# A change to a kernel

A Trainium2 kernel in raw Bass. Each change is traced through the code before it is run; then its result is given, and at the end why.

## The inputs

The reference program's inputs, by name, type and shape:

~~~text
L0_attn_embeddings: float32 [8, 512, 128]
L0_attn_Wq: float32 [16, 128, 8]
L0_attn_bq: float32 [16, 8]
L0_attn_Wk: float32 [16, 128, 8]
L0_attn_bk: float32 [16, 8]
L0_attn_Wv: float32 [16, 128, 8]
L0_attn_bv: float32 [16, 8]
L0_attn_Wo: float32 [128, 128]
L0_attn_bo: float32 [128]
L0_ffn_gate_w: float32 [8, 128]
L0_ffn_gate_b: float32 [8]
L0_ffn_w1: float32 [8, 128, 176]
L0_ffn_b1: float32 [8, 176]
L0_ffn_w3: float32 [8, 128, 176]
L0_ffn_b3: float32 [8, 176]
L0_ffn_w2: float32 [8, 176, 128]
L0_ffn_b2: float32 [8, 128]
L0_ffn_sw1: float32 [128, 176]
L0_ffn_sb1: float32 [176]
L0_ffn_sw3: float32 [128, 176]
L0_ffn_sb3: float32 [176]
L0_ffn_sw2: float32 [176, 128]
L0_ffn_sb2: float32 [128]
L0_c: float32 [8, 128]
L0_wmod: float32 [128, 768]
L1_attn_W_qkv: float32 [128, 384]
L1_attn_b_qkv: float32 [384]
L1_attn_W_proj: float32 [128, 128]
L1_attn_b_proj: float32 [128]
L1_ffn_W_fc: float32 [512, 128]
L1_ffn_W_proj: float32 [128, 512]
L1_c: float32 [8, 128]
L1_wmod: float32 [128, 768]
~~~

## The kernel

This version passes the check below. Parts that the changes do not touch are left out, as marked.

~~~python
from contextlib import ExitStack
import concourse.bass as bass
from concourse import mybir
F32 = mybir.dt.float32
F32R = mybir.dt.float32r
BF16 = mybir.dt.bfloat16
U32 = mybir.dt.uint32
ALU = mybir.AluOpType
ACT = mybir.ActivationFunctionType
AX = mybir.AxisListType
P = 128
NBATCH, SEQ, D = 8, 512, 128
HEADS, DK = 16, 8
# ... lines 14 to 16 left out
EPS = 1e-5
EXPERTS, HID = 8, 176
ROUTE_STEPS = 14
ALL_EXP = EXPERTS + 1
SHARED = -(-HID // P)
ROUTED = EXPERTS * HID // P
HTILES = SHARED + ROUTED
HPAD = HTILES * P
HID_END = HID - P
RW_AT = 64
# ... lines 27 to 33 stand in the diff
CH_SA, CH_CA, CH_GA, CH_SB, CH_CB, CH_GB = range(6)
Q_PARTS = (0, 0, 1, 1, 0, 2)
K_PARTS = (0, 1, 0, 1, 2, 0)
ROWS_H = 64
ROWS_M = 62
R_SHIFT = 62
ALIBI_SHIFT = 40.0
DENS = 1
VW = 32
def offsets(*widths):
# ... lines 44 to 52 left out
def experts_of(j):
    cuts = sorted({j * P, (j + 1) * P} | {e * HID for e in range(EXPERTS) if j * P < e * HID < (j + 1) * P})
    return [(a // HID, a - j * P, z - j * P) for a, z in zip(cuts, cuts[1:])]
# ... lines 56 to 61 left out
def semaphores(nc, ctx, phase, names):
    return {n: ctx.enter_context(nc.semaphore(f"{phase}_{n}")) for n in names.split()}
# ... lines 64 to 67 left out
def setup_phase(nc, dram, sb):
    x, ident = sb["x"], sb["ident"]
    with ExitStack() as ctx:
        def tile(name, shape, dt=F32):
            return ctx.enter_context(nc.sbuf_tensor(name, shape, dt))
        cT = tile("cT", [P, 2, NBATCH])
        half = tile("c_tanh", [P, 2, NBATCH])
# ... lines 75 to 80 left out
        ps = ctx.enter_context(nc.psum_tensor("setup_ps", [P, 3, 512], F32))
        fb = ctx.enter_context(nc.psum_tensor("setup_front", [P, 4, 512], F32))
        s = semaphores(nc, ctx, "su", "c x0 wmod columns load zero ident tanh sil mm mods scaled chain vp bop")
        front = sb["at"][0]
        s["apart"] = sb["apart"]
        block = ctx.enter_context(nc.Block())
        @block.sync
        def _(sp):
# ... lines 89 to 98 left out
            sp.dma_start(sb["rows"][:], dram["rows"].partition_broadcast(P)).then_inc(s["load"], 16)
# ... lines 100 to 103 left out
            sp.wait_ge(s["load"], 16)
        @block.gpsimd
        def _(g):
# ... lines 107 to 117 left out
            g.wait_ge(front["s_read"], 2)
            front_split(g, sb, front, "q", 0)
        @block.scalar
        def _(a):
            a.wait_ge(s["c"], 16)
            nc.scalar.activation(half[:], cT[:], ACT.Tanh, scale=0.5).then_inc(s["tanh"], 1)
# ... lines 124 to 135 left out
        def _(t):
# ... lines 137 to 159 left out
            t.wait_ge(front["s_read"], 1)
# ... lines 161 to 171 left out
        def _(v):
# ... lines 173 to 182 left out
            v.scalar_tensor_tensor(sil2[:], half[:], 1.0, cT[:], ALU.add, ALU.mult).then_inc(s["chain"], 1)
# ... lines 184 to 207 left out
            v.wait_ge(s["load"], 16)
# ... lines 209 to 213 left out
            v.wait_ge(front["s_read"], 3)
            v.wait_ge(front["r"], 1)
            v.tensor_tensor(full[:], full[:], parts["k0"][:], ALU.subtract).then_inc(front["r"], 1)
# ... lines 217 to 221 left out
            v.tensor_tensor(parts["k2"][:], full[:], parts["k1"][:], ALU.subtract).then_inc(front["p2"], 1)
# ... lines 223 to 226 left out
def finish_gather(sp, sb, s, b):
    sp.wait_ge(s["oev"], GROUPS * (b + 1))
    if b > 0:
        sp.wait_ge(s["ctx"], b)
# ... lines 231 to 247 left out
def finish_context(v, sb, s, b):
    v.wait_ge(s["gath"], 16 * (b + 1))
    v.wait_ge(s["dden"], 16 * GROUP * (b + 1))
    v.tensor_tensor(sb["ctxT"][:], sb["ctxN"][:], sb["denB"][:], ALU.mult).then_inc(s["ctx"], 1)
# ... lines 252 to 260 left out
def finish_project(pe, sb, s, b, bank):
    pe.wait_ge(s["ctx"], b + 1)
    pe.wait_ge(s["wog"], 2 * (b + 1))
    for t in range(TILES):
        last = pe.matmul(bank[:, t * P:(t + 1) * P], sb["ctxT"][:, t * P:(t + 1) * P], sb["wog"][:],
                         start=True, stop=True)
    return last
def finish_add(v, sb, s, b, bank):
    xb = sb["x"][:, b * SEQ:(b + 1) * SEQ]
    v.tensor_tensor(xb, xb, bank, ALU.add).then_inc(s["xup"], 1)
# ... lines 271 to 274 left out
        last = v.bn_stats(sb["st"][:, t, :], sb["x"][:, n * SEQ + t * P:n * SEQ + (t + 1) * P])
# ... lines 276 to 279 left out
        last = v.bn_aggr(sb["mv"][:, t, :], sb["st"][:, t, :])
# ... lines 281 to 290 left out
        last = p.tensor_scalar(sb["xn"][:, t, :], sb["x"][:, n * SEQ + t * P:n * SEQ + (t + 1) * P],
                               sb["nmean"][:, t:t + 1], sb["rstd"][:, t:t + 1], ALU.add, ALU.mult)
# ... lines 293 to 296 left out
        last = pe.transpose(out[:, t * P:(t + 1) * P], sb["xn"][:, t, :], sb["ident"][:])
    last.then_inc(s["s_fill"], 1)
def front_project(pe, sb, s, layer, which, out):
    w, hT = sb[f"wqkv{layer}"], sb["hT"]
    if which == "v":
        for t in range(TILES):
            last = pe.matmul(out[:, t * P:(t + 1) * P], hT[:, t * P:(t + 1) * P], w[:, 2 * D:3 * D],
                             start=True, stop=True)
    else:
        last = pe.matmul(out, w[:, 0:D] if which == "q" else w[:, D:2 * D], hT[:], start=True, stop=True)
    last.then_inc(s["s_fill"], 1)
def front_hT(nc, sb, s, layer, n, src):
    nc.scalar.activation(sb["hT"][:], src, ACT.Identity, bias=sb["mods"][:, layer, 0, n:n + 1],
                         scale=sb["mods"][:, layer, 1, n:n + 1]).then_inc(s["s_read"], 1)
def front_qk(nc, sb, s, layer, which, src):
# ... lines 312 to 314 left out
    nc.scalar.activation(sb["full"][which][:], src, ACT.Identity, bias=bias).then_inc(s["s_read"], 1)
def front_v(nc, sb, s, n, src):
    nc.scalar.activation(sb["VP"][:, n % 2, :, :, 0::VW // DK], src.rearrange("p (t h d) -> p t h d", t=TILES, h=HEADS),
                         ACT.Copy).then_inc(s["s_read"], 1)
def front_split(p, sb, s, which, n):
    full, parts = sb["full"][which], sb["parts"]
    k = 2 * n + (1 if which == "q" else 2)
    p.tensor_tensor(full[:], full[:], parts[f"{which}0"][:], ALU.subtract).then_inc(s["r"], 1)
# ... lines 323 to 325 left out
    p.tensor_tensor(parts[f"{which}2"][:], full[:], parts[f"{which}1"][:], ALU.subtract).then_inc(s["p2"], 1)
def front_rows(sp, dram, sb, layer, half, sem):
    for r in range(2):
        sp.dma_start(sb["QP"][6 + r::DK, half], dram[f"spareq{layer}"][r]).then_inc(sem, 16)
        sp.dma_start(sb["KP"][6 + r::DK, half], dram[f"sparek{layer}"][r]).then_inc(sem, 16)
def front_stack(sp, sb, s, which, n, read, parts=(0, 1, 2)):
    k = 2 * n + (1 + which)
    for part in parts:
        if part == 0:
            sp.wait_ge(s["s_read"], read)
# ... lines 336 to 343 left out
def lead_scores(pe, sb, s, m, out):
# ... lines 345 to 350 left out
    else:
        pe.wait_ge(s["m_read"], m)
    for c in range(2):
        p0 = ROWS_H * c
        last = pe.matmul(out[:, c, :], sb["QP"][p0:p0 + ROWS_M, 0, 2 * G + a, qt * P:(qt + 1) * P],
                         sb["KP"][p0:p0 + ROWS_M, 0, 2 * G + a, :], start=True, stop=True)
    last.then_inc(s["m_fill"], 1)
def lead_reduce(v, sb, s, m, src):
    G, t = divmod(m, 2 * TILES)
    v.wait_ge(s["m_fill"], m + 1)
    v.tensor_reduce(sb["mx"][:, G % 2, :, t % 2, t // 2], src, AX.X, ALU.max).then_inc(s["m_read"], 1)
def group_shifts(p, sb, s, G, shift):
# ... lines 363 to 367 left out
    p.tensor_tensor(nmx[:, G % 2, 1, :], nm32[:, G % 2, :], nmx[:, G % 2, 0, :], ALU.subtract).then_inc(s["nmx"], 1)
# ... lines 369 to 373 left out
def scaled_values(p, sb, s, n, read):
    p.wait_ge(s["s_read"], read)
    cols = sb["VD"][:, n % 2, :, :, 0::VW // DK]
    p.tensor_tensor(cols, sb["VP"][:, n % 2, 0:TILES - 1, :, 0::VW // DK],
                    sb["decay"][:].unsqueeze(1).unsqueeze(3).to_broadcast([P, TILES - 1, HEADS, DK]),
                    ALU.mult).then_inc(s["vd"], 1)
def attention_phase(nc, dram, sb, layer):
    causal = layer == 0
# ... lines 382 to 384 left out
    with ExitStack() as ctx:
        def tile(name, shape, dt=F32):
            return ctx.enter_context(nc.sbuf_tensor(f"{ph}_{name}", shape, dt))
        if causal:
            E0 = tile("E0", [P, 2, GROUP, SEQ])
            E13 = tile("E13", [P, 2, GROUP, SEQ])
            E2 = tile("E2", [P, 2, 2, SEQ])
            maskq, maskk = sb["maskq"], sb["maskk"]
        else:
            E = tile("E", [P, TILES, GROUP, SEQ])
            VD, factor, decay = sb["VD"], sb["factor"], sb["decay"]
        mx, nm32, nmx, nrow = (sb[n] for n in ("mx", "nm32", "nmx", "nrow"))
        def bank(name, n=1):
            return ctx.enter_context(nc.psum_tensor(f"{ph}_{name}", [P, n, 512], F32))
        Mb, Sb, Ob = bank("Mb", 4), bank("Sb", 3), bank("Ob")
        s = sb["attention"] = sb["at"][layer]
        ex, spk = sb["ex"], sb["sp"]
        pk = [s["stackedq"], s["stackedk"]]
        mrow = [s[f"rows{g}"] for g in range(GROUPS)]
        block = ctx.enter_context(nc.Block())
        last_b = NBATCH - 1
        ALLG = NBATCH * GROUPS
        BPG = 6 if causal else 8
        LEAD = 11 if causal else LEAD1
        START = -LEAD if causal else 0
        BPB = BPG * GROUPS
        BEATS = BPB * NBATCH
# ... lines 412 to 421 left out
        END = BEATS + OEV_AT - BPG + 1
        NEXT_FILLS = {(6, 16): "eln", (6, 20): "elog", (7, 10): "erw"} if causal else {(6, 20): "sln"}
# ... lines 424 to 428 left out
        def slots_S(beat):
            if not 0 <= beat < BEATS:
# ... lines 431 to 457 left out
        s_slot, m_slot = {}, {}
        for name in (("ln", 0), ("q", 0), ("k", 0), ("v", 0)):
            s_slot[name] = len(s_slot)
        if not causal:
            s_slot[("max", 0)] = len(s_slot)
            for m in range(LEAD):
                m_slot[("max",) + divmod(m, BPG)] = m
        for beat in range(START, END):
            for name in slots_S(beat) + fills(beat):
                s_slot[name] = len(s_slot)
            if m_of(beat) is not None:
                m_slot[("max",) + m_of(beat)] = len(m_slot)
            if out_of(beat) is not None:
                m_slot[("out", out_of(beat))] = len(m_slot)
        def done_S(b):
            G = GROUPS * (b + 1) - 1
            return s_slot[("exp", G, BPG - 1, 1)] + 1
        @block.tensor
        def _(pe):
            def open_S(name):
                n = s_slot[name]
                if n >= 3:
                    pe.wait_ge(s["s_read"], n - 2)
                return Sb[:, n % 3, :]
            def open_M(name):
                n = m_slot[name]
                if n >= 2:
                    pe.wait_ge(s["m_read"], n - 1)
                return Mb[:, 2 * (n % 2):2 * (n % 2) + 2, :]
# ... lines 487 to 489 left out
            def project(which, n):
                out = open_S((which, n))
                pe.wait_ge(s["s_read"], s_slot[("ln", n)] + 1)
# ... lines 493 to 498 left out
            def max_score(G, t):
# ... lines 500 to 517 left out
                elif t < 4:
                    qt = 3 - t // 2
                    for c in range(2):
                        rows = slice(ROWS_H * c, ROWS_H * (c + 1))
# ... lines 522 to 525 left out
                else:
                    qt = 5 - t
                    w = (qt + 1) * P
                    for c in range(2):
                        rows = slice(ROWS_H * c, ROWS_H * (c + 1))
# ... lines 531 to 556 left out
            def weights_of(b, G, kt, i, lo):
                h = GROUP * (G % GROUPS) + i
                if not causal and lo >= (kt + 1) * P:
                    return VD[:, b % 2, kt, h, :]
                return VP[:, b % 2, kt, h, :]
            def values(G, off):
                b = G // GROUPS
                for kt, lo, hi in CHUNKS[off]:
                    pe.wait_ge(s["diag"], UNITS * G + UNIT_OF[kt] + 1)
                    if kt == 0 and lo == 0:
                        if G > 0:
                            pe.wait_ge(s["oev"], G)
                        if G % GROUPS == 0:
                            pe.wait_ge(s["s_read"], s_slot[("v", b)] + 1)
# ... lines 571 to 573 left out
                    spans = [(lo, cut), (cut, hi)] if not causal and lo < cut < hi else [(lo, hi)]
                    for q0, q1 in spans:
                        for i in range(GROUP):
# ... lines 577 to 586 left out
                            last = pe.matmul(Ob[VW * i:VW * (i + 1), 0, q0:q1], weights_of(b, G, kt, i, q0), moving,
                                             start=(kt == 0 and q0 == 0), stop=False, skip_group_check=True)
                    last.then_inc(s["pv"], 1)
            def start_spikes():
                out = open_S(("sln", 0))
                pe.wait_ge(spk["norm"], 1)
# ... lines 593 to 595 left out
            def start_experts(name):
                out = open_S((name, 0))
                if name == "eln":
                    pe.wait_ge(ex["norm"], 1)
                    for t in range(TILES):
                        last = pe.transpose(out[:, t * P:(t + 1) * P], sb["xn"][:, t, :], sb["ident"][:])
                elif name == "elog":
                    pe.wait_ge(s["s_read"], s_slot[("eln", 0)] + 1)
                    for t in range(TILES):
                        last = pe.matmul(out[:, t * EXPERTS:(t + 1) * EXPERTS], sb["hT"][:, t * P:(t + 1) * P],
                                         sb["gate_w"][:], start=True, stop=True)
                else:
                    pe.wait_ge(ex["ch"], ROUTE_STEPS)
# ... lines 609 to 614 left out
            for beat in range(START, END):
# ... lines 616 to 625 left out
                for G, off in zip(*chunks(beat)):
                    values(G, off)
                for name in fills(beat):
                    if name[0] == "max":
                        if not causal:
                            max_T(name[1])
                    elif name[0] == "ln":
                        norm_T(name[1])
                    elif name[0][0] == "e":
                        start_experts(name[0])
                    elif name[0] == "sln":
                        start_spikes()
                    else:
# ... lines 639 to 644 stand in the diff
                n = s_slot[name]
                a.wait_ge(s["s_fill"], n + 1)
                return Sb[:, n % 3, :]
            def read_hT(n):
                src = filled(("ln", n))
                front_hT(nc, sb, s, layer, n, src)
            def read_qk(which, n):
                src = filled((which, n))
                if n > 0:
# ... lines 654 to 660 left out
            def shift_rows(G):
# ... lines 662 to 664 left out
                nc.scalar.activation(nrow[:, G % 2, :], src[0:32, 0:P // 2].bitcast(BF16), ACT.Copy)\
                  .then_inc(s["s_read"], 1)
            def exp(G, t, c):
# ... lines 668 to 678 left out
                nc.scalar.activation(dst, src, ACT.Exp).then_inc(s["s_read"], 1)
            def start_spikes():
                src = filled(("sln", 0))
                nc.scalar.activation(sb["hT"][:], src, ACT.Identity, bias=sb["mods"][:, 1, 2, 0:1],
                                     scale=sb["mods"][:, 1, 3, 0:1]).then_inc(s["s_read"], 1)
            def start_experts(name):
                src = filled((name, 0))
                if name == "eln":
                    nc.scalar.activation(sb["hT"][:], src, ACT.Identity, bias=sb["mods"][:, 0, 2, 0:1],
                                         scale=sb["mods"][:, 0, 3, 0:1]).then_inc(s["s_read"], 1)
                elif name == "elog":
                    nc.scalar.activation(sb["route"]["raw"][:], src[:, 0:TILES * EXPERTS].rearrange("p (t e) -> p t e", t=TILES),
                                         ACT.Copy).then_inc(s["s_read"], 1)
                else:
                    a.wait_ge(ex["zero"], 1)
                    nc.scalar.activation(sb["hs"][RW_AT:RW_AT + ALL_EXP, 0, 1, :], src[0:ALL_EXP, :], ACT.Copy)\
                      .then_inc(s["s_read"], 1)
            def read_O(G):
# ... lines 697 to 701 left out
                nc.scalar.activation(Oev[:, g, :], Ob[:, 0, :], ACT.Copy).then_inc(s["oev"], 1)
            for beat in range(START, END):
# ... lines 704 to 712 left out
                if causal and beat % BPB == 12 and 1 <= beat // BPB <= 3:
                    w, src = ((sb["w_raw"]["w1"], "w1"), (sb["w_raw"]["w3"], "w3"), (sb["w2"], "w2"))[beat // BPB - 1]
                    a.dma_start(w[:], dram[src]).then_inc(sb["experts_loaded"], 16)
                if causal and divmod(beat, BPB) == (4, 12):
                    a.wait_ge(sb["experts_loaded"], 48)
                    nc.scalar.activation(sb["hi"]["w3"][:], sb["w_raw"]["w3"][:], ACT.Copy).then_inc(ex["hi3"], 1)
                if causal and divmod(beat, BPB) == (7, 1):
                    route_exp(nc, a, sb, ex, 0)
                for name in fills(beat):
# ... lines 722 to 730 left out
                    elif name[0] == "sln":
# ... lines 732 to 735 left out
        def _(v):
            def reduce_max(G, t):
                n = m_slot[("max", G, t)]
# ... lines 739 to 741 left out
                src = Mb[:, 2 * (n % 2):2 * (n % 2) + 2, :]
                if not causal:
                    v.tensor_reduce(mx[:, G % 2, :, t % 2, t // 2], src, AX.X, ALU.max).then_inc(s["m_read"], 1)
                elif t < 4:
                    qt = 3 - t // 2
                    v.tensor_reduce(mx[:, G % 2, :, t % 2, qt], src[:, :, 0:(qt + 1) * P], AX.X, ALU.max)\
                     .then_inc(s["m_read"], 1)
                else:
                    qt = 5 - t
                    v.tensor_reduce(mx[:, G % 2, :, :, qt],
                                    src[:, :, 0:2 * (qt + 1) * P].rearrange("p c (a w) -> p c a w", a=2),
                                    AX.X, ALU.max).then_inc(s["m_read"], 1)
            def add_out(b):
                n = m_slot[("out", b)]
                v.wait_ge(s["m_fill"], n + 1)
                finish_add(v, sb, s, b, Mb[:, 2 * (n % 2), :])
                v.wait_ge(s["xup"], b + 1)
                v.sem_inc(s["m_read"], 1)
            for beat in range(START, END):
# ... lines 761 to 771 left out
                        v.wait_ge(sb["x_rest"], 16)
                    front_stats(v, sb, s, n + 2)
                if at == LN_AT - 6 and 2 <= n + 2 <= last_b:
                    front_aggregate(v, sb, s, n + 2)
                if causal and (n, at) == (4, 3):
                    v.wait_ge(sb["experts_loaded"], 48)
                    v.tensor_scalar(sb["hi"]["w1"][:], sb["w_raw"]["w1"][:], 1.0, None, ALU.mult).then_inc(ex["hi1"], 1)
                if causal and (n, at) == (4, 15):
                    v.wait_ge(ex["hi1"], 1)
                    v.tensor_tensor(sb["lo"]["w1"][:], sb["w_raw"]["w1"][:], sb["hi"]["w1"][:].bitcast(F32), ALU.subtract)\
# ... lines 782 to 788 stand in the diff
                    v.wait_ge(s["s_fill"], s_slot[("ln", last_b)] + 1)
                    expert_normalise(v, sb, ex, 0)
                if causal and (n, at) == (6, 23):
                    v.wait_ge(s["s_read"], s_slot[("elog", 0)] + 1)
                    route_shift(v, sb, ex, 0, sb["route"]["raw"][:])
                if causal and (n, at) == (7, 3):
                    route_softmax(v, sb, ex, 0)
                if causal and (n, at) == (7, 5):
                    route_top(v, sb, ex, 0)
                if causal and (n, at) == (7, 7):
                    route_weights(v, sb, ex, 0)
                if not causal and (n, at) == (6, 12):
                    v.wait_ge(s["norm"], NBATCH)
                    spike_stats(v, sb, spk, 0)
                if not causal and (n, at) == (6, 16):
                    v.wait_ge(s["s_fill"], s_slot[("ln", last_b)] + 1)
                    spike_normalise(v, sb, spk, 0)
                if not causal and (n, at) == (7, 2):
                    spike_stats(v, sb, spk, 1)
                if not causal and (n, at) == (7, 6):
                    v.wait_ge(s["s_fill"], s_slot[("sln", 0)] + 1)
                    spike_normalise(v, sb, spk, 1)
                if at == RECIP_AT and 1 <= n <= last_b:
                    finish_recip(v, sb, s, n - 1)
                if not causal and (n, at) == (1, CTX_AT):
                    v.wait_ge(ex["xup"], NBATCH)
# ... lines 815 to 817 left out
        def _(p):
            def normalise(n):
                if n > 0:
                    p.wait_ge(s["s_fill"], s_slot[("ln", n - 1)] + 1)
                front_normalise(p, sb, s, n)
            def split(which, n):
                p.wait_ge(s["s_read"], s_slot[(which, n)] + 1)
                front_split(p, sb, s, which, n)
            def shifts(G):
                p.wait_ge(s["m_read"], m_slot[("max", G, BPG - 1)] + 1)
                if G >= 2:
                    p.wait_ge(s["s_fill"], s_slot[("max", G - 2)] + 1)
                group_shifts(p, sb, s, G, SHIFT)
            def decayed(n):
                scaled_values(p, sb, s, n, s_slot[("v", n)] + 1)
            def diagonal(G, u):
                if not causal:
                    p.wait_ge(s["s_read"], s_slot[("exp", G, 2 * u + 1, 1)] + 1)
# ... lines 836 to 840 left out
                p.wait_ge(s["s_read"], s_slot[("exp", G, 2 * u + 1, 1)] + 1)
# ... lines 842 to 851 left out
            for beat in range(START, END + 2):
# ... lines 853 to 863 left out
                if not causal and beat == 0:
                    xb = sb["x"][:, last_b * SEQ:]
                    p.wait_ge(ex["t1"], NBATCH)
                    p.tensor_tensor(xb, xb, sb["ctxT"][:], ALU.add).then_inc(ex["xup"], 1)
# ... lines 868 to 879 left out
                if not causal and (n, at) in ((6, 13), (7, 3)):
                    spike_powers(p, sb, spk, n - 6)
                if causal and (n, at) == (6, 6):
                    p.memset(sb["hs"][:, :, 1, :], 0.0).then_inc(ex["zero"], 1)
                if causal and (n, at) == (6, 12):
                    expert_powers(p, sb, ex, 0)
                if causal and (n, at) == (6, 18):
                    p.wait_ge(s["s_read"], s_slot[("eln", 0)] + 1)
                    expert_split(p, sb, ex, 0, sb["h_hi0"][:], sb["h_lo0"][:])
# ... lines 889 to 895 left out
        def _(sp):
            def stack(n, which):
                if n >= 2:
                    sp.wait_ge(s["s_fill"], done_S(n - 2))
                front_stack(sp, sb, s, which, n, s_slot[("qk"[which], n)] + 1)
            def send_rows(G):
                sp.wait_ge(s["s_read"], s_slot[("max", G)] + 1)
# ... lines 903 to 908 left out
            for b in range(NBATCH):
# ... lines 910 to 923 left out
                if b == 0 and not causal:
                    for name in ("wfc", "wproj"):
                        sp.dma_start(sb[name][:], dram[name]).then_inc(spk["load"], 16)
# ... lines 927 to 941 left out
            if causal:
                sp.wait_ge(s["s_read"], s_slot[("erw", 0)] + 1)
                sp.dma_start(sb["rw_dram"][0], sb["hs"][RW_AT:RW_AT + EXPERTS, 0, 1, :]).then_inc(ex["rwd"], 16)
# ... lines 945 to 947 left out
        last = v.bn_stats(r["st"][:, t, :], sb["x"][:, bn * SEQ + t * P:bn * SEQ + (t + 1) * P])
# ... lines 949 to 951 left out
        last = v.bn_aggr(r["mv"][:, t, :], r["st"][:, t, :])
# ... lines 953 to 958 left out
def expert_normalise(v, sb, s, bn):
    v.wait_ge(s["rstd"], bn + 1)
    for t in range(TILES):
        last = v.tensor_scalar(sb["xn"][:, t, :], sb["x"][:, bn * SEQ + t * P:bn * SEQ + (t + 1) * P],
                               sb["route"]["mv"][:, t, 0:1], sb["route"]["rstd"][:, t:t + 1], ALU.subtract, ALU.mult)
    last.then_inc(s["norm"], 1)
def expert_split(p, sb, s, bn, h_hi, h_lo):
    p.tensor_scalar(h_hi, sb["hT"][:], 1.0, 0.0, ALU.mult, ALU.add).then_inc(s["hhi"], 1)
    p.wait_ge(s["hhi"], bn + 1)
    p.tensor_tensor(h_lo, sb["hT"][:], h_hi.bitcast(F32), ALU.subtract).then_inc(s["hlo"], 1)
# ... lines 969 to 971 left out
def route_shift(v, sb, s, bn, logits):
# ... lines 973 to 976 left out
    route_step(v, s, bn, 2, v.tensor_tensor(r["lg"][:], logits, each(r["top"][:], EXPERTS), ALU.subtract))
def route_exp(nc, a, sb, s, bn):
    a.wait_ge(s["ch"], ROUTE_STEPS * bn + 2)
    nc.scalar.activation(sb["route"]["ex"][:], sb["route"]["lg"][:], ACT.Exp).then_inc(s["exp"], 1)
def route_softmax(v, sb, s, bn):
    r = sb["route"]
    v.wait_ge(s["exp"], bn + 1)
    route_step(v, s, bn, 3, v.tensor_reduce(r["sm"][:], r["ex"][:], AX.X, ALU.add))
    route_step(v, s, bn, 4, v.reciprocal(r["rs"][:], r["sm"][:]))
    route_step(v, s, bn, 5, v.tensor_tensor(r["sc"][:], r["ex"][:], each(r["rs"][:], EXPERTS), ALU.mult))
# ... lines 987 to 990 left out
        last = v.max(r["m8"][:, t, :], r["bi"][:, t, :])
    route_step(v, s, bn, 7, last)
    for t in range(TILES):
        last = v.max_index(r["i8"][:, t, :], r["m8"][:, t, :], r["bi"][:, t, :])
    route_step(v, s, bn, 8, last)
def route_weights(v, sb, s, bn):
    r = sb["route"]
    def chosen(k):
        return r["i8f"][:, :, k:k + 1].to_broadcast([P, TILES, EXPERTS])
    numbers = both(sb["iota8"][:], TILES)
    route_step(v, s, bn, 9, v.tensor_copy(r["i8f"][:], r["i8"][:]))
    route_step(v, s, bn, 10, v.tensor_tensor(r["k1"][:], numbers, chosen(0), ALU.is_equal))
    route_step(v, s, bn, 11, v.tensor_tensor(r["k2"][:], numbers, chosen(1), ALU.is_equal))
# ... lines 1004 to 1009 stand in the diff
    with ExitStack() as ctx:
        def tile(name, shape, dt=F32):
            return ctx.enter_context(nc.sbuf_tensor(f"ex_{name}", shape, dt))
        hi, lo, w2, hs, rw = sb["hi"], sb["lo"], sb["w2"], sb["hs"], sb["route"]["rw"]
        xn, hT = sb["xn"], sb["hT"]
        h_hi = [sb["h_hi0"], tile("h_hi1", [P, SEQ], F32R)]
        h_lo = [sb["h_lo0"], tile("h_lo1", [P, SEQ], F32R)]
        R = tile("R", [P, RING, SEQ])
        up3 = tile("up3", [P, 2, SEQ])
        z = tile("z", [P, 2, SEQ])
        th = tile("th", [P, 2, SEQ])
        hh = tile("hh", [P, 2, SEQ])
        t1 = tile("t1", [P, SEQ])
        front = {**sb, "xn": sb["denB"][:].rearrange("p (t d) -> p t d", t=TILES), "hT": sb["ctxN"]}
        def bank(name, n=1):
            return ctx.enter_context(nc.psum_tensor(f"ex_{name}", [P, n, 512], F32))
        Ab, Bb, Fb, Yb, Tb = bank("Ab", 2), bank("Bb", 2), bank("Fb", 2), bank("Yb"), bank("Tb")
        s = sb["ex"]
        at = sb["attention"]
        nx = sb["at"][1]
        block = ctx.enter_context(nc.Block())
        N = HTILES
        last_b = NBATCH - 1
        def is_int(b, k):
            return isinstance(b, int) and b == k
        LN, LOGITS, RW = range(3)
        def batches(body):
            for b in range(NBATCH):
                body(b, b % 2)
        @block.sync
        def _(sp):
            def send_weights(bn, half):
# ... lines 1042 to 1044 left out
                sp.dma_start(sb["rw_dram"][half], hs[RW_AT:RW_AT + EXPERTS, half, 1, :]).then_inc(s["rwd"], 16)
            def spread_weights(bn, half, tiles):
                sp.wait_ge(s["rwd"], 16 * (bn + 1))
                for j in tiles:
# ... lines 1049 to 1051 left out
                    for e, p0, p1 in experts_of(j):
                        sp.dma_start(R[p0:p1, r % RING, :], sb["rw_dram"][half, e:e + 1, :].partition_broadcast(p1 - p0))\
# ... lines 1054 to 1069 left out
            sp.wait_ge(nx["s_read"], 5)
            group_rows(sp, sb, nx, 0)
        @block.gpsimd
        def _(p):
            def split(bn, half):
                if bn >= 2:
                    p.wait_ge(s["up"], N * bn - N)
                p.wait_ge(s["hT"], bn + 1)
                expert_split(p, sb, s, bn, h_hi[half][:], h_lo[half][:])
# ... lines 1079 to 1082 left out
            def body(b, half):
                if not is_int(b, last_b):
                    expert_powers(p, sb, s, b + 1)
                    split(b + 1, 1 - half)
# ... lines 1087 to 1093 left out
                if b == 2:
                    p.wait_ge(nx["table"], 32)
                    p.wait_ge(nx["vdz"], 1)
                    for half in range(2):
                        p.tensor_scalar(sb["VD"][:, half, :, :, DENS],
# ... lines 1099 to 1102 left out
                if b == FRONT_AT:
                    for i, which in enumerate("qk"):
                        p.wait_ge(nx["s_read"], 2 + i)
                        front_split(p, front, nx, which, 0)
                if b == last_b:
# ... lines 1108 to 1110 left out
                    p.wait_ge(nx["m_read"], 2 * TILES)
# ... lines 1112 to 1114 left out
        def _(a):
            def read_hT(bn):
                a.wait_ge(s["fill"], 3 * bn + (LN + 1))
                if not is_int(bn, 0):
                    a.wait_ge(s["hlo"], bn)
                nc.scalar.activation(hT[:], Tb[:, 0, :], ACT.Identity, bias=mods[:, 0, 2, bass.ds(bn, 1)],
                                     scale=mods[:, 0, 3, bass.ds(bn, 1)]).then_inc(s["hT"], 1)
                a.wait_ge(s["hT"], bn + 1)
                a.sem_inc(s["free"], 1)
            def read_rw(bn, half):
# ... lines 1125 to 1128 left out
                nc.scalar.activation(hs[RW_AT:RW_AT + ALL_EXP, half, 1, :], Tb[0:ALL_EXP, 0, :], ACT.Copy)\
# ... lines 1130 to 1132 left out
            def up_bias(b, j, n):
                q = (13 * (n % 2) + j) % 2
                a.wait_ge(s["up"], N * b + (j + 1))
                if not (is_int(b, 0) and j < 2):
                    a.wait_ge(s["z"], N * b + (j - 1))
                if j == 1:
                    rows = slice(RW_AT, RW_AT + HID_END)
                    nc.scalar.activation(up3[0:HID_END, q, :], Ab[rows, q, :], ACT.Identity, bias=b3[rows, j:j + 1])\
                      .then_inc(s["u3"], 1)
                    return
                nc.scalar.activation(up3[:, q, :], Bb[:, q, :], ACT.Identity, bias=b3[:, j:j + 1]).then_inc(s["u3"], 1)
# ... lines 1144 to 1157 left out
            def start_next(step):
                src = Fb[:, 0, :]
# ... lines 1160 to 1166 left out
            def shift_rows():
                a.wait_ge(nx["s_fill"], 5)
                nc.scalar.activation(sb["nrow"][:, 0, :], Tb[0:32, 0, 0:P // 2].bitcast(BF16), ACT.Copy)\
                  .then_inc(nx["s_read"], 1)
            def body(b, half):
                for j in range(N):
                    up_bias(b, j, half)
# ... lines 1174 to 1177 left out
                    if not is_int(b, last_b):
# ... lines 1179 to 1182 left out
                        if j == 11:
                            read_rw(b + 1, 1 - half)
                    silu(b, j, half)
            a.sem_inc(s["hT"], 1)
# ... lines 1187 to 1189 left out
        def _(v):
            def logits_of(bn):
                v.wait_ge(s["fill"], 3 * bn + (LOGITS + 1))
                return Tb[:, 0, 0:TILES * EXPERTS].rearrange("p (t e) -> p t e", t=TILES)
            def product(b, j, n):
# ... lines 1195 to 1199 left out
                v.scalar_tensor_tensor(z[0:rows, q, :], Ab[0:rows, q, :], b1[0:rows, j:j + 1], up3[0:rows, q, :],
# ... lines 1201 to 1209 left out
            def gated(b, t1):
# ... lines 1211 to 1213 left out
                v.tensor_tensor(t1[:].rearrange("p (t d) -> p t d", t=TILES),
                                Yb[:, 0, :].rearrange("p (t d) -> p t d", t=TILES),
                                gate[:, bass.ds(b, 1), :].to_broadcast([P, TILES, P]), ALU.mult).then_inc(s["t1"], 1)
            def body(b, half):
                for j in range(N):
                    product(b, j, half)
# ... lines 1220 to 1225 left out
                    if is_int(b, 0) and j == 7:
                        v.wait_ge(s["proj"], 1)
                        finish_add(v, sb, at, last_b, Fb[:, 0, :])
# ... lines 1229 to 1233 left out
                    if not is_int(b, last_b):
# ... lines 1235 to 1238 left out
                        if j == 2:
                            v.wait_ge(s["hT"], b + 1)
# ... lines 1241 to 1251 left out
                    if lead in LEAD_AT:
                        lead_reduce(v, sb, nx, LEAD_AT.index(lead), Fb[:])
                    if j >= SHARED:
                        hidden(b, j, half)
# ... lines 1256 to 1258 left out
        def _(pe):
            def norm_T(bn):
# ... lines 1261 to 1263 left out
                for t in range(TILES):
                    last = pe.transpose(Tb[:, 0, t * P:(t + 1) * P], xn[:, t, :], ident[:])
                last.then_inc(s["fill"], 1)
            def logits(bn):
                pe.wait_ge(s["free"], 3 * bn + LOGITS)
                pe.wait_ge(s["hT"], bn + 1)
                for t in range(TILES):
                    last = pe.matmul(Tb[:, 0, t * EXPERTS:(t + 1) * EXPERTS], hT[:, t * P:(t + 1) * P], gate_w[:],
                                     start=True, stop=True)
                last.then_inc(s["fill"], 1)
            def rw_T(bn):
                pe.wait_ge(s["free"], 3 * bn + RW)
                pe.wait_ge(s["ch"], ROUTE_STEPS * (bn + 1))
                for t in range(TILES):
                    last = pe.transpose(Tb[0:ALL_EXP, 0, t * P:(t + 1) * P], rw[:, t, :], ident[:])
                last.then_inc(s["fill"], 1)
            def up(b, j, half):
                q = (13 * half + j) % 2
                if j == 0:
# ... lines 1283 to 1294 stand in the diff
                    if j == 0 and not is_int(b, 0):
                        pe.wait_ge(s["t1"], b)
                    if j == 1:
                        pe.wait_ge(s["rwT"], b + 1)
                    hidden = hs[:, half, j, :]
                else:
                    r = ROUTED * b + j - SHARED
                    pe.wait_ge(s["hh"], r + 1)
                    hidden = hh[:, r % 2, :]
                for t in range(TILES):
                    last = pe.matmul(Yb[:, 0, t * P:(t + 1) * P], hidden[:, t * P:(t + 1) * P], w2[:, j, :],
                                     start=(j == 0 and t == 0), stop=(j == N - 1), skip_group_check=True)
                last.then_inc(s["down"], 1)
                if j == N - 1:
                    pe.wait_ge(s["down"], N * b + N)
# ... lines 1310 to 1316 stand in the diff
                        down(b - 1, N - 2 + j, 1 - half)
                    if is_int(b, 0) and j == 6:
                        finish_project(pe, sb, at, last_b, Fb[:, 0, :]).then_inc(s["proj"], 1)
                    if b == FRONT_AT and j in (1, 3, 5, 7):
                        step = j // 2
                        if step == 0:
                            pe.wait_ge(at["xup"], NBATCH)
                            front_transpose(pe, front, nx, 0, Fb[:, 0, :])
                        else:
                            pe.wait_ge(nx["s_read"], step)
                            front_project(pe, front, nx, 1, "qkv"[step - 1], Fb[:, 0, :])
                    if (b, j) in LEAD_AT:
                        m = LEAD_AT.index((b, j))
                        if m == 0:
                            pe.wait_ge(nx["s_read"], 4)
                        lead_scores(pe, sb, nx, m, Fb)
                    if b == last_b and j == 8:
                        pe.wait_ge(s["free"], 3 * NBATCH)
                        pe.wait_ge(nx["nmx"], 1)
                        pe.transpose(Tb[0:32, 0, 0:P // 2].bitcast(BF16), sb["nmx"][:, 0].rearrange("p a c -> p (a c)"),
# ... lines 1337 to 1351 left out
        last = v.bn_stats(sb["st"][:, t, :], sb["x"][:, bn * SEQ + t * P:bn * SEQ + (t + 1) * P])
# ... lines 1353 to 1355 left out
        last = v.bn_aggr(sb["mv"][:, t, :], sb["st"][:, t, :])
# ... lines 1357 to 1362 left out
def spike_normalise(v, sb, s, bn):
    v.wait_ge(s["rstd"], bn + 1)
    for t in range(TILES):
        last = v.tensor_scalar(sb["xn"][:, t, :], sb["x"][:, bn * SEQ + t * P:bn * SEQ + (t + 1) * P],
                               sb["mv"][:, t, 0:1], sb["rstd"][:, t:t + 1], ALU.subtract, ALU.mult)
    last.then_inc(s["norm"], 1)
def spike_phase(nc, dram, sb, out):
    x, ident, gate, mods = (sb[n] for n in ("x", "ident", "gateB1", "mods"))
    wfc, wproj, xn = sb["wfc"], sb["wproj"], sb["xn"]
    FT = FFN // P
    last_b = NBATCH - 1
    with ExitStack() as ctx:
        def tile(name, shape, dt=F32):
            return ctx.enter_context(nc.sbuf_tensor(f"sp_{name}", shape, dt))
        hT = [sb["hT"], tile("hT1", [P, SEQ])]
        relu = tile("relu", [P, FT, SEQ])
        sq = tile("sq", [P, 2, FT, SEQ])
        cnt = tile("cnt", [P, 2, SEQ])
        t1 = tile("t1", [P, SEQ])
        def bank(name, n=1):
            return ctx.enter_context(nc.psum_tensor(f"sp_{name}", [P, n, 512], F32))
        Ub, Yb, Tb, Pb = bank("Ub", FT), bank("Yb", 2), bank("Tb"), bank("Pb")
        levels = spike_levels()
        cut = SEQ // TILES
        s = sb["sp"]
        at = sb["attention"]
        block = ctx.enter_context(nc.Block())
        @block.gpsimd
        def _(p):
            def gated(b):
                p.wait_ge(s["lvl"], STEPS * (b + 1))
                if b > 0:
                    p.wait_ge(s["xup"], b)
                end = cut if b == last_b else SEQ
                tiles = end // P
# ... lines 1398 to 1411 left out
        def _(sp):
            finish_gather(sp, sb, at, last_b)
            finish_spread(sp, sb, at, last_b)
            def store(b, lo, hi):
                sp.dma_start(out[b].rearrange("(t p) d -> p t d", p=P)[:, lo // P:hi // P, :],
                             x[:, b * SEQ + lo:b * SEQ + hi].rearrange("p (t d) -> p t d", d=P))\
# ... lines 1418 to 1425 left out
        def _(pe):
            def norm_T(bn):
                if bn >= 2:
                    pe.wait_ge(s["hT"], bn)
                pe.wait_ge(s["norm"], bn + 1)
                for t in range(TILES):
                    last = pe.transpose(Tb[:, 0, t * P:(t + 1) * P], xn[:, t, :], ident[:])
                last.then_inc(s["fill"], 1)
            def up(b, f):
                if f == 0 and b > 0:
                    pe.wait_ge(s["hT"], b + 1)
                if b > 0:
                    pe.wait_ge(s["relu"], FT * (b - 1) + f + 1)
                pe.matmul(Ub[:, f, :], wfc[:, f * P:(f + 1) * P], hT[b % 2][:], start=True, stop=True).then_inc(s["up"], 1)
            def down(b, f):
                pe.wait_ge(s["sq"], FT * b + (f + 1))
                if f == 0 and b >= 2:
                    pe.wait_ge(s["lvl"], STEPS * (b - 1))
                for t in range(TILES):
                    last = pe.matmul(Yb[:, b % 2, t * P:(t + 1) * P], sq[:, b % 2, f, t * P:(t + 1) * P], wproj[:, f, :],
                                     start=(f == 0 and t == 0), stop=(f == FT - 1), skip_group_check=True)
                last.then_inc(s["down"], 1)
# ... lines 1448 to 1454 stand in the diff
                        down(b - 1, f)
                if b == 1:
                    finish_project(pe, sb, at, last_b, Pb[:, 0, :]).then_inc(s["proj"], 1)
            for f in range(FT):
                down(last_b, f)
        @block.scalar
        def _(a):
            def read_hT(bn):
                a.wait_ge(s["fill"], bn + 1)
                if bn >= 2:
                    a.wait_ge(s["up"], FT * (bn - 1))
                nc.scalar.activation(hT[bn % 2][:], Tb[:, 0, :], ACT.Identity, bias=mods[:, 1, 2, bn:bn + 1],
                                     scale=mods[:, 1, 3, bn:bn + 1]).then_inc(s["hT"], 1)
            def squared(b, f):
                a.wait_ge(s["relu"], FT * b + f + 1)
                if b >= 2:
                    a.wait_ge(s["down"], FT * (b - 2) + f + 1)
                nc.scalar.activation(sq[:, b % 2, f, :], relu[:, f, :], ACT.Square).then_inc(s["sq"], 1)
            a.sem_inc(s["hT"], 1)
            a.sem_inc(s["fill"], 1)
            for b in range(NBATCH):
                for f in range(FT):
                    a.wait_ge(s["up"], FT * b + (f + 1))
                    if b > 0:
                        a.wait_ge(s["sq"], FT * (b - 1) + f + 1)
                    nc.scalar.activation(relu[:, f, :], Ub[:, f, :], ACT.Relu).then_inc(s["relu"], 1)
# ... lines 1481 to 1484 left out
                squared(b, FT - 1)
        @block.vector
        def _(v):
            def level(b, k):
                out, src = cnt[:, b % 2, :], Yb[:, b % 2, :]
                if k == 0:
                    v.wait_ge(s["down"], FT * b + FT)
# ... lines 1492 to 1497 left out
            for b in range(NBATCH + 1):
# ... lines 1499 to 1507 left out
                if b == 2:
                    v.wait_ge(s["proj"], 1)
                    finish_add(v, sb, at, last_b, Pb[:, 0, :])
# ... lines 1511 to 1521 left out
def build(nc, dram, out):
    with ExitStack() as ctx:
        sb = {}
        def tile(name, shape, dt=F32):
            sb[name] = ctx.enter_context(nc.sbuf_tensor(name, shape, dt))
# ... lines 1527 to 1551 left out
        tile("hT", [P, SEQ])
# ... lines 1553 to 1556 left out
        sb["parts"] = {n: ctx.enter_context(nc.sbuf_tensor(n, [P, SEQ], BF16)) for n in ("q0", "q1", "q2", "k0", "k1", "k2")}
        sb["full"] = {n: ctx.enter_context(nc.sbuf_tensor(f"full_{n}", [P, SEQ], F32)) for n in "qk"}
        sb["at"] = [semaphores(
            nc, ctx, f"at{layer}", "const const2 table veps rstd norm s_fill s_read m_fill m_read stackedq stackedk "
            "rows0 rows1 rows2 rows3 r p1 p2 nm0 nmx diag vd vdz pv oev compact gath rden rdram dden ctx wog brow xup")
# ... lines 1562 to 1565 left out
        sb["keep"] = ctx
# ... lines 1567 to 1569 left out
        tile("rows", [P, ROWS["end"]])
        for layer in range(2):
            for i, n in enumerate("AB"):
                k = 2 * layer + i
                sb[f"gate{n}{layer}"] = sb["gates"][:, :, k * P:(k + 1) * P]
        for whole, parts in (("columns", COLUMNS), ("rows", ROWS)):
            names = list(parts)
            for n, after in zip(names, names[1:]):
                sb[n] = sb[whole][:, parts[n]:parts[after]]
        for n in ("x1", "x_rest", "gates_late", "gates_sent", "gates_ready", "stored", "apart"):
            sb[n] = ctx.enter_context(nc.semaphore(n))
        sb["sp"] = semaphores(nc, ctx, "sp", "load stats veps rstd norm fill hT up relu sq down lvl gate proj t1 t1v xup xupv")
        setup_phase(nc, dram, sb)
        with ExitStack() as expert_ctx:
            def expert_tile(name, shape, dt=F32):
                return expert_ctx.enter_context(nc.sbuf_tensor(f"ex_{name}", shape, dt))
            sb["ex"] = semaphores(nc, expert_ctx, "ex", "loaded zero hi1 lo1 hi3 stats veps rstd norm fill free hT hhi "
                                  "hlo proj ch exp rwT rwd up u3 z th hh down y t1 xup")
            sb["experts_loaded"] = sb["ex"]["loaded"]
            sb["spread"] = semaphores(nc, expert_ctx, "ex_spread", " ".join(str(c) for c in range(RING)))
            sb["rw_dram"] = nc.dram_tensor("rw_dram", (2, EXPERTS, SEQ), F32, kind="Internal").ap()
            for n in ("hi", "lo"):
                sb[n] = {w: expert_tile(f"{w}_{n}", [P, HPAD], F32R) for w in ("w1", "w3")}
            sb["w2"] = expert_tile("w2", [P, HTILES, D])
            sb["hs"] = expert_tile("hs", [P, 2, SHARED, SEQ])
            for n in ("h_hi0", "h_lo0"):
                sb[n] = expert_tile(n, [P, SEQ], F32R)
            sb["route"] = {n: expert_tile(n, [P, TILES] + shape, dt) for n, shape, dt in (
                ("st", [6], F32), ("mv", [2], F32), ("ve", [], F32), ("rstd", [], F32), ("raw", [EXPERTS], F32),
                ("top", [], F32), ("lg", [EXPERTS], F32), ("ex", [EXPERTS], F32), ("sm", [], F32), ("rs", [], F32),
                ("sc", [EXPERTS], F32), ("bi", [EXPERTS], F32), ("m8", [8], F32), ("i8", [8], U32), ("i8f", [8], F32),
                ("k1", [EXPERTS], F32), ("k2", [EXPERTS], F32), ("k12", [EXPERTS], F32), ("rw", [ALL_EXP], F32))}
            with ExitStack() as raw_ctx:
                sb["w_raw"] = {n: raw_ctx.enter_context(nc.sbuf_tensor(f"{n}_raw", [P, HPAD], F32)) for n in ("w1", "w3")}
                attention_phase(nc, dram, sb, 0)
            for name, shape in (("factor", [P, HEADS, P]), ("decay", [P, HEADS]),
                                ("VD", [P, 2, TILES - 1, HEADS, VW])):
                sb[name] = ctx.enter_context(nc.sbuf_tensor(name, shape, F32, side="right"))
            expert_phase(nc, dram, sb)
        tile("wfc", [P, FFN])
        tile("wproj", [P, FFN // P, P])
# ... lines 1611 to 1637 left out
def constants(np):
# ... lines 1639 to 1659 left out
    half = np.arange(ROWS_H)[:, None]
    mq = np.where(p[None] // 2 == half, np.where(p[None] % 2, 2.0 ** -40, 1.0), 0.0)
    mk = np.where(p[None] // 2 > half, -2.0 ** 100, np.where(p[None] == 2 * half + 1, -2.0 ** 34, 0.0))
# ... lines 1663 to 1666 left out
def layout(np, i):
# ... lines 1668 to 1692 left out
    for n in ("1", "3"):
        up = np.asarray(i[f"L0_ffn_w{n}"]).transpose(1, 0, 2).reshape(D, EXPERTS * HID)
        shared, sb = np.zeros((D, SHARED * P), np.float32), np.zeros(SHARED * P, np.float32)
# ... lines 1696 to 1701 left out
        d[f"w{n}"] = f(np.concatenate([shared, up], 1))
# ... lines 1703 to 1713 left out
    d["wfc"] = f(np.asarray(i["L1_ffn_W_fc"]).T)
    d["wproj"] = f(np.asarray(i["L1_ffn_W_proj"]).T.reshape(FFN // P, P, D).transpose(1, 0, 2))
# ... lines 1716 to 1728 left out
~~~

## The check

Each version is built for the chip and then run in the instruction-level simulator with its race detector on. The run must end, and the outputs must be finite and agree with the reference within bounds. A version can fail by a data race, a semaphore race, a deadlock, NaN or inf, wrong values, a read of memory that it has not written, or a refusal by the build. The simulator fills memory that was never written with NaN and refuses most reads of bytes that still belong to an earlier tile.

## Change 1, to the kernel above

~~~diff
--- before.py
+++ after.py
@@ -27,7 +27,7 @@
 RING = 6
 FRONT_AT = 4
 LEAD1 = 14
-LEAD_AT = [(5, 4), (5, 9), (5, 11), (6, 1), (6, 3), (6, 9), (6, 11), (7, 0), (7, 2), (7, 5), (7, 7), (7, 9), (7, 10), (7, 11)]
+LEAD_AT = [(5, 4), (5, 6), (5, 9), (5, 11), (6, 1), (6, 3), (6, 6), (6, 9), (6, 11), (7, 0), (7, 2), (7, 5), (7, 7), (7, 9)]
 FFN = 512
 STEPS, BETA = 5, 0.9
 GATE_MIN = 0.25
@@ -639,6 +639,20 @@
                         project(*name)
                 if not causal and out_of(beat) is not None:
                     out_proj(out_of(beat))
+                if causal and beat in (BEATS, BEATS + 1):
+                    j = beat - BEATS
+                    pe.wait_ge(s["m_read"], len(m_slot))
+                    pe.wait_ge(ex["hlo"], 1)
+                    pe.wait_ge(sb["experts_loaded"], 48)
+                    pe.wait_ge(ex["lo1"], 2)
+                    expert_up(pe, sb, 0, j, sb["h_hi0"][:], sb["h_lo0"][:], (Mb[:, j, :], Mb[:, 2 + j, :]))
+                if not causal and BEATS <= beat < BEATS + FFN // P:
+                    f = beat - BEATS
+                    pe.wait_ge(s["m_read"], len(m_slot))
+                    pe.wait_ge(s["s_read"], s_slot[("sln", 0)] + 1)
+                    pe.wait_ge(spk["load"], 32)
+                    pe.matmul(Mb[:, f, :], sb["wfc"][:, f * P:(f + 1) * P], sb["hT"][:], start=True, stop=True)\
+                      .then_inc(spk["up"], 1)
         @block.scalar
         def _(a):
             def filled(name):
@@ -782,7 +796,8 @@
                      .then_inc(ex["lo1"], 1)
                 if causal and (n, at) == (5, 3):
                     v.wait_ge(ex["hi3"], 1)
-                    v.tensor_tensor(sb["lo"]["w3"][:], sb["w_raw"]["w3"][:], sb["hi"]["w3"][:].bitcast(F32), ALU.subtract)
+                    v.tensor_tensor(sb["lo"]["w3"][:], sb["w_raw"]["w3"][:], sb["hi"]["w3"][:].bitcast(F32), ALU.subtract)\
+                     .then_inc(ex["lo1"], 1)
                 if causal and (n, at) == (6, 10):
                     expert_stats(v, sb, ex, 0)
                 if causal and (n, at) == (6, 14):
@@ -1004,6 +1019,14 @@
     route_step(v, s, bn, 12, v.tensor_tensor(r["k12"][:], r["k1"][:], r["k2"][:], ALU.add))
     route_step(v, s, bn, 13, v.memset(r["rw"][:, :, EXPERTS:ALL_EXP], 1.0))
     route_step(v, s, bn, 14, v.tensor_tensor(r["rw"][:, :, 0:EXPERTS], r["sc"][:], r["k12"][:], ALU.mult))
+def expert_up(pe, sb, b, j, h_hi, h_lo, out):
+    cols = slice(j * P, (j + 1) * P)
+    hi, lo = sb["hi"], sb["lo"]
+    for bank, w in zip(out, ("w1", "w3")[0:1 if j == 1 else 2]):
+        pe.matmul(bank, hi[w][:, cols], h_hi, start=True, stop=False)
+        pe.matmul(bank, hi[w][:, cols], h_lo, start=False, stop=False)
+        last = pe.matmul(bank, lo[w][:, cols], h_hi, start=False, stop=True)
+    last.then_inc(sb["ex"]["up"], 1)
 def expert_phase(nc, dram, sb):
     x, ident, gate, mods = sb["x"], sb["ident"], sb["gateB0"], sb["mods"]
     gate_w, b1, b3 = (sb[n] for n in ("gate_w", "b1", "b3"))
@@ -1283,12 +1306,7 @@
                     pe.wait_ge(s["hlo"], b + 1)
                 if not (is_int(b, 0) and j < 2):
                     pe.wait_ge(s["z"], N * b + (j - 1))
-                cols = slice(j * P, (j + 1) * P)
-                for bankk, w in ((Ab, "w1"), (Bb, "w3"))[0:1 if j == 1 else 2]:
-                    pe.matmul(bankk[:, q, :], hi[w][:, cols], h_hi[half][:], start=True, stop=False)
-                    pe.matmul(bankk[:, q, :], hi[w][:, cols], h_lo[half][:], start=False, stop=False)
-                    last = pe.matmul(bankk[:, q, :], lo[w][:, cols], h_hi[half][:], start=False, stop=True)
-                last.then_inc(s["up"], 1)
+                expert_up(pe, sb, b, j, h_hi[half][:], h_lo[half][:], (Ab[:, q, :], Bb[:, q, :]))
             def down(b, j, half):
                 if j < SHARED:
                     pe.wait_ge(s["th"], N * b + (j + 1))
@@ -1310,7 +1328,8 @@
                     pe.sem_inc(s["y"], 1)
             def body(b, half):
                 for j in range(N):
-                    up(b, j, half)
+                    if b > 0 or j >= 2:
+                        up(b, j, half)
                     if j >= 2:
                         down(b, j - 2, half)
                     elif not is_int(b, 0):
@@ -1448,7 +1467,8 @@
             pe.wait_ge(s["load"], 32)
             for b in range(NBATCH):
                 for f in range(FT):
-                    up(b, f)
+                    if b > 0:
+                        up(b, f)
                     if f == 1 and b < last_b:
                         norm_T(b + 1)
                     if b > 0:
~~~

### Trace

1. The hunks, in order.
- `LEAD_AT`: still 14 pairs. (7,10) and (7,11) go, (5,6) and (6,6) come. It schedules score fills of `Fb` and their reductions.
- Attention PE tail, causal: at `BEATS` and `BEATS + 1`, `expert_up` writes `Mb[:, j]` and `Mb[:, 2+j]` and increments `ex["up"]`.
- Attention PE tail, non-causal: four matmuls into `Mb[:, f]`, each incrementing `spk["up"]`.
- Vector (5,3): the `lo["w3"]` subtraction now increments `ex["lo1"]`.
- New helper `expert_up`, and `up` in the expert phase calls it.
- Expert PE body: `up` is skipped for b=0, j=0 and 1.
- Spike PE loop: `up` is skipped for b=0.

2. Does `LEAD_AT` still match its consumers? The new list has 4 entries in batch 5, 5 in batch 6 and 5 in batch 7, so 14 = `LEAD1`. N = 2 + 11 = 13, so j runs 0 to 12 and every pair exists. The smallest gap was 1 ((7,9),(7,10)) and is now 2. `pe.wait_ge(s["m_read"], m)` holds the next fill of both `Fb` banks until the previous reduction is done, and more spacing only loosens that. The first pair stays (5,4), with its `nx["s_read"]` wait of 4. Entry m=7 moves to (6,9), before gpsimd's `m_read >= 8`. Group 1 then uses the other `mx` half, `G % 2`. Lines 345 to 350 and the definition of `lead` are left out; the printed lines give no fault.

3. Are the operands of `expert_up` ready in the attention phase? `lo1` gets one increment at (4,15) and one at (5,3), both from vector, so 2 is reachable and covers the second subtraction. That one waited for `hi3`, and the first waited for `hi1`, so both `hi` tiles are complete as well. `experts_loaded` reaches 3×16 = 48 and the wait asks for all of it, so DMA increments that arrive out of order cannot satisfy it early. `h_hi0` and `h_lo0` come from `expert_split` at (6,18), whose second operation increments `hlo` to 1. All four names are the tiles the expert phase used.

4. Can the `m_read` wait of the tail be met and does it protect the banks? `m_slot` has one entry per maximum and one per `out`; `reduce_max` increments once each and `add_out` once each, so the total equals `len(m_slot)`. For layer 1, the 14 leads count through `lead_reduce` on `nx["m_read"]`. Maxima are filled ahead by `LEAD`. The final output is projected in the following phase. `out_of` is left out, but the last output before that belongs to batch 7 by the printed finishing calls. With every read complete, no vector read of `Mb` overlaps the PE writes. `values` writes only `Ob`, another bank.

5. Do the beats exist? `END = BEATS + OEV_AT - BPG + 1` must be at least `BEATS + 2` (causal) and `BEATS + 4` (non-causal). The values of `OEV_AT` are left out, so nothing is charged here.

6. Does the count on `up` stay the same? Causal: beat `BEATS` gives 1, `BEATS + 1` gives 2, then j=2 of batch 0 gives 3. Scalar's `a.wait_ge(s["up"], N * b + (j + 1))` wants 1, 2, 3. The increment sits on the last matmul, and the Trainium skill's page "TensorE: Matmul & The Clock Gate" states that matmuls complete in program order, so it covers both banks. In the spike phase, four increments give 4, and `up(1, 0)` raises it to 5, as `FT * b + f + 1` expects.

7. Which waits left with the removed calls? For b=0, j=0 the wait for `hlo >= 1` goes; the attention tail has it. The `z` wait was already skipped for j<2. Batch 0, j=2 waits `z >= 1` before writing bank 0 again. Spike `up(0, f)` had no waits of its own; the load wait of 32 stands in both places, and the `sln` read wait covers `sb["hT"]`. `read_hT(1)` writes the other buffer, `hT1`, and bn=2 waits for `up >= 4`, which covers the moved matmuls.

8. Are the operand shapes and start flags legal? Each output is [128, 512] fp32, 2048 bytes, one bank. The first matmul of each trio has `start=True`. The j=1 call has one pair in the `zip`, so only bank 1 is written. The float32r operands are those of the removed lines.

9. Do the physical banks agree? Attention allocates `Mb` 4, `Sb` 3, `Ob` 1: banks 0-3, 4-6, 7. The expert phase allocates `Ab` 2, `Bb` 2, `Fb` 2, `Yb`, `Tb`. If the allocator places them in order, `Ab[:, j]` is bank j and `Bb[:, j]` bank 2+j. The spike phase has `Ub` on banks 0-3. The numbers therefore coincide with `Mb`, and a missed address is not the suspicion.

10. Who writes those bytes under the name that is read? In the expert phase the first readers are scalar `up_bias(0, 0)`, reading `Bb[:, q, :]` with q=0, and vector `product`, reading `Ab[0:rows, q, :]`. In the old code `up(0, 0)` wrote `Ab[:, 0, :]` and `Bb[:, 0, :]` before them. In the new code `if b > 0 or j >= 2` removes both writes. The only writer is `expert_up` through `(Mb[:, j, :], Mb[:, 2 + j, :])`, a tensor whose context closes with `attention_phase`, before `bank("Ab", 2)` and `bank("Bb", 2)` are allocated.

11. Can anything write bank 2 as `Bb` before the read? The PE reaches its first `up` at j=2, which waits for `z >= 1`. `z` comes from `product(0, 0)`, which consumes `up3[0]`, the result of that first scalar read. So the read always precedes any `Bb` write. At that moment the bytes still belong to `Mb`, an earlier tile, and the check refuses such a read.

12. Does the kernel carry other data this way? In the printed code, values that cross a phase live in `sb` tiles (such as `hT` and `hs`), and the last projection is given a bank of the new phase: `finish_project(..., Fb[:, 0, :])`. No PSUM value crosses under a new name. The spike phase repeats the pattern with `relu(0, f)` reading `Ub[:, f, :]`, which only `Mb[:, f, :]` filled.

13. Weighing: ordering, counts and operands hold in the printed lines, with `OEV_AT` the one unseen count. The hand-over through a released tensor is met on every schedule, first at the scalar read of `Bb[:, 0, :]`. On hardware the bytes would be right, but the simulator's ownership rule is expected to stop the run there. Some doubt remains over whether that rule tracks raw PSUM tensors across contexts.

Verdict before the run: it reads memory that it has not written, or goes out of bounds (chance of passing: 42 in 100).

### Result

The version read memory that it had not written, or went out of bounds.

~~~text
RuntimeError: Attempt to read data for psum tensor ex_Bb (id: 7) accessed memory that's potentially conflicting with
  - at0_Mb (line 398, 
~~~

## Trying a fix

Steps 10, 11 and 12 found this fault. The message, cut after line 398, names `ex_Bb` as the tensor read and `at0_Mb` as the conflicting one. One four-bank tensor must outlive the phases and serve as `Mb`, `Ab`/`Bb` and `Ub`, covering the spike hand-over too.

~~~diff
--- before.py
+++ after.py
@@ -397,5 +397,5 @@
         def bank(name, n=1):
             return ctx.enter_context(nc.psum_tensor(f"{ph}_{name}", [P, n, 512], F32))
-        Mb, Sb, Ob = bank("Mb", 4), bank("Sb", 3), bank("Ob")
+        Mb, Sb, Ob = sb["Mb"], bank("Sb", 3), bank("Ob")
         s = sb["attention"] = sb["at"][layer]
         ex, spk = sb["ex"], sb["sp"]
@@ -1047,5 +1047,6 @@
         def bank(name, n=1):
             return ctx.enter_context(nc.psum_tensor(f"ex_{name}", [P, n, 512], F32))
-        Ab, Bb, Fb, Yb, Tb = bank("Ab", 2), bank("Bb", 2), bank("Fb", 2), bank("Yb"), bank("Tb")
+        Ab, Bb = sb["Mb"][:, 0:2, :], sb["Mb"][:, 2:4, :]
+        Fb, Yb, Tb = bank("Fb", 2), bank("Yb"), bank("Tb")
         s = sb["ex"]
         at = sb["attention"]
@@ -1401,5 +1402,5 @@
         def bank(name, n=1):
             return ctx.enter_context(nc.psum_tensor(f"sp_{name}", [P, n, 512], F32))
-        Ub, Yb, Tb, Pb = bank("Ub", FT), bank("Yb", 2), bank("Tb"), bank("Pb")
+        Ub, Yb, Tb, Pb = sb["Mb"], bank("Yb", 2), bank("Tb"), bank("Pb")
         levels = spike_levels()
         cut = SEQ // TILES
@@ -1601,4 +1602,5 @@
         sb["sp"] = semaphores(nc, ctx, "sp", "load stats veps rstd norm fill hT up relu sq down lvl gate proj t1 t1v xup xupv")
         setup_phase(nc, dram, sb)
+        sb["Mb"] = ctx.enter_context(nc.psum_tensor("Mb", [P, 4, 512], F32))
         with ExitStack() as expert_ctx:
             def expert_tile(name, shape, dt=F32):
~~~

Writer and reader now name one live tensor. Its four banks plus four more fill the eight in every later phase: 4+3+1 in attention, 4+2+1+1 in the expert and spike phases. Setup releases its seven banks first. `Ab` and `Bb` become slices, which are indexed as before. The remaining risk is the unseen `OEV_AT`: too few tail beats in layer 1 would leave `spk["up"]` short. A pass is likely. Chance of passing: 85 in 100.

The patched version passed the check.

The run confirms that one live tensor meets the ownership rule and that all awaited `up` counts arrive, so layer 1 has its tail beats, the risk that the forecast raised. The patch cures the fault; it adds no wait and keeps the whole change, giving up only the release of four banks between phases. If the phases already placed their tensors as step 9 guesses, the instructions touch the same bytes as before, and what the patch changes is that writer and reader now name one tensor. The `Ub` hunk was not tested alone, and the patched version was not run on a chip.

## Why change 1 failed

The deciding rule comes from the check: most reads of bytes that still belong to an earlier tile are refused, and the scalar read of `Bb[:, 0, :]` is such a read. Before the change, `up(0, 0)` and `up(0, 1)` wrote through `Ab` and `Bb` themselves, and spike `up(0, f)` through `Ub`. The PSUM page says that nothing resets PSUM data within a process. If the new tensors fell on the same banks in the same order, a chip would read the right sums; that placement is not printed.

The trace in hindsight. Step 10 decided it by asking who writes the bytes under the name that is read; step 11 showed that no write to `Bb` can precede the read.

Step 1, "`expert_up` writes `Mb[:, j]` and `Mb[:, 2+j]`" at both beats, is false for j = 1, where the `zip` leaves one pair, as step 8 says.

Step 2 speaks of "more spacing", but not every gap grows: from (5,4) to the next entry the gap falls from 5 to 2. The `m_read` wait still guards each fill after the first.

Step 4, "the last output before that belongs to batch 7", is false: batch 7's output is projected in the next phase into `Fb` or `Pb`, so the last one inside attention is batch 6's.

Steps 2, 4 and 5 leaned on left-out lines, and step 9 on a guess at placement. Step 13 states without that condition that the bytes would be right on hardware. The message settles the closing doubt about raw PSUM tensors. The passing run bears out the beats that step 5 left open. Step 12's second place, `Ub`, is mended in the patched version.

To carry over. When a change moves a write to on-chip memory into an earlier phase and skips the original write, check that the later reader uses the same tensor, still allocated, and not merely a new tensor expected at the same addresses.
